# A change to a kernel

A Trainium2 kernel in raw Bass for eight cores. Each change is traced through the code before it is run; then its result is given, and at the end why.

## The inputs

From the reference program:

~~~python
kernel_name = 'mk_flamingo_gated_d2_seqx_r4_b06db5'
~~~

The reference program's inputs, by name, type and shape, before any split over the cores:

~~~text
x: float32 [16, 128, 256]
ctx_1024: float32 [16, 128, 256]
g_xattn: float32 [2]
g_ffn: float32 [2]
L0_xattn_W_Q: float32 [256, 1024]
L0_xattn_W_K: float32 [256, 1024]
L0_xattn_W_V: float32 [256, 1024]
L0_xattn_W_O: float32 [1024, 256]
L0_ffn_gate_w: float32 [32, 256]
L0_ffn_gate_up_w: float32 [32, 256, 256]
L0_ffn_down_w: float32 [32, 256, 128]
L1_xattn_Wq: float32 [256, 256]
L1_xattn_bq: float32 [256]
L1_xattn_Wk: float32 [256, 256]
L1_xattn_bk: float32 [256]
L1_xattn_Wv: float32 [256, 256]
L1_xattn_bv: float32 [256]
L1_ffn_router_w: float32 [4, 256]
L1_ffn_rn_g: float32 [256]
L1_ffn_rn_b: float32 [256]
L1_ffn_w1: float32 [4, 256, 512]
L1_ffn_ln_g: float32 [4, 512]
L1_ffn_ln_b: float32 [4, 512]
L1_ffn_w2: float32 [4, 512, 256]
L1_ffn_on_g: float32 [256]
L1_ffn_on_b: float32 [256]
~~~

## The kernel

This version passes the check below. Parts that the changes do not touch are left out, as marked.

~~~python
from contextlib import ExitStack
import concourse.bass as bass
from concourse import mybir
F32 = mybir.dt.float32
F32R = mybir.dt.float32r
ALU = mybir.AluOpType
ACT = mybir.ActivationFunctionType
AX_X = mybir.AxisListType.X
CORES = 8
P = 128
D = 256
KC = D // P
SEQS, SEQ = 16, 128
TILES = SEQS // CORES
TOK = TILES * SEQ
HEADS, DH = 16, 64
HD = HEADS * DH
CH = HD // P
UH = 8
UNITS = TILES * HEADS // UH
UC = UH // 2
EXPERTS, TOPK, XD = 32, 8, 128
UP = KC * 2 * XD
EW = UP + D
PAIRS = EXPERTS // 2
RAW_SLOTS = 3
SPLIT_SLOTS = 8
WK_PARTS, WQ_PARTS = ((0, 2), (2, 4), (4, 8)), ((0, 4), (4, 8))
H_SLOTS = 3
XA_AT = CH - 4
DENSE_FROM = 22
# ... lines 32 to 34 left out
EPS_LN = 1e-5
EPS_GATE = 1e-8
PASSES = ((0, 0), (0, 1), (1, 0))
NORMS = ([("A", 2)] + [(f"{n}{t}", 1) for n in "BCD" for t in range(TILES)] + [("R", 2)]
         + [(f"H{e}{t}", 1) for e in range(E1) for t in range(TILES)] + [(f"O{t}", 1) for t in range(TILES)])
NORM_NO = {name: n for n, (name, _) in enumerate(NORMS)}
NORM_AT = {name: sum(k for _, k in NORMS[:n]) for n, (name, _) in enumerate(NORMS)}
NORM_TILES = sum(k for _, k in NORMS)
SMALL = {"g": 4, "gate": KC * EXPERTS, "router": KC * E1, "bq": KC, "bk": KC, "rn_g": KC, "rn_b": KC,
         "ln_g": E1 * HC1, "ln_b": E1 * HC1, "bv": D, "on_g": D, "on_b": D}
RING_JOBS = ([f"K{c}" for c in range(CH)] + [f"Q{c}" for c in range(CH)] + [f"V{n}" for n in range(4)]
# ... lines 46 to 48 left out
def program(nc, dram):
    with ExitStack() as stack:
        def sb(name, shape, dt=F32, where=stack):
            return where.enter_context(nc.sbuf_tensor(name, shape, dt))
        def pair(name, shape, where=stack):
            return [sb(f"{name}_hi", shape, F32R, where), sb(f"{name}_lo", shape, F32R, where)]
        def bank(name):
            return stack.enter_context(nc.psum_tensor(name, [P, 512], F32))
        def sems(names):
            return [stack.enter_context(nc.semaphore(n)) for n in names.split()]
# ... lines 59 to 75 left out
        rmean = sb("rmean", [P, TILES])
        ones, warm = sb("ones", [P, P]), sb("warm", [P, 2])
        small = sb("small", [P, sum(SMALL.values())])
        vec, at = {}, 0
# ... lines 80 to 98 left out
            kT, qT = (sb(n, [P, CH, TOK], F32, a) for n in ("kT", "qT"))
            oT_hi = sb("oT_hi", [P, CH, TOK], F32R, a)
            v, vs = (sb(n, [P, TILES, HD], F32, a) for n in ("v", "vs"))
            probs = sb("probs", [P, TILES, HEADS, SEQ], F32, a)
        with ExitStack() as over_a:
            wo_hi = sb("wo_hi", [P, CH, D], F32R, over_a)
            wq_lo, wv_lo = (sb(f"{n}_lo", [P, KC, HD], F32R, over_a) for n in ("wq", "wv"))
            wo_lo = sb("wo_lo", [P, CH, D], F32R, over_a)
            for n in ("kT", "qT"):
                sb(f"under_{n}", [P, CH, TOK], F32, over_a)
            cw = {n: sb(n, [P, KC, D], F32, over_a) for n in ("ak_raw", "av_raw")}
            sb("under_oT", [P, CH * TOK - 2 * KC * D], F32, over_a)
            for n in ("v", "vs"):
                sb(f"under_{n}", [P, TILES, HD], F32, over_a)
            wq_hi, wv_hi = (sb(f"{n}_hi", [P, KC, HD], F32R, over_a) for n in ("wq", "wv"))
        with ExitStack() as over_wq:
            sb("under_wk", [P, KC, HD], F32, over_wq)
            oT_lo = sb("oT_lo", [P, CH, TOK], F32R, over_wq)
        wq, wv, wo_parts, oT_parts = [wq_hi, wq_lo], [wv_hi, wv_lo], [wo_hi, wo_lo], [oT_hi, oT_lo]
        with ExitStack() as d:
            wd_raw = {n: sb(f"{n}_raw", [P, E1, KC * H1], F32, d) for n in ("w1", "w2")}
            w1 = pair("w1", [P, E1, KC * H1], d)
            z = sb("z", [P, 2, TILES, H1], F32, d)
            a32 = sb("a32", [P, 4, 2, TOK], F32, d)
            oacc, xb, oz, out = (sb(n, [P, TILES, D], F32, d) for n in ("oacc", "xb", "oz", "outs"))
            stack.push(d.pop_all())
        with ExitStack() as b:
            moe_raw = sb("moe_raw", [P, RAW_SLOTS, 2, EW], F32, b)
            moe = pair("moe", [P, SPLIT_SLOTS, EW], b)
            silu, h32 = (sb(n, [P, 2, TOK], F32, b) for n in ("silu", "h32"))
            hx = pair("hx", [P, H_SLOTS, TOK], b)
        with ExitStack() as c:
            xcT = sb("xcT", [P, KC, TOK], F32, c)
            cp, cpT = (sb(n, [P, TILES, P], F32, c) for n in ("cp", "cpT"))
            xdT = pair("xdT", [P, KC, TOK], c)
            w2 = pair("w2", [P, E2S, HC1 * D], c)
            ax = pair("ax", [P, 4, 2, TOK], c)
            stack.push(c.pop_all())
        ring = [bank(f"ring{n}") for n in range(2)]
        sc = [bank(f"sc{n}") for n in range(4)]
        py = [bank(f"py{n}") for n in range(2)]
        ctx_in, x_in, wv_in, wo_in, cw_in, aq_in, small_in, wd_in, out_done = sems(
            "ctx_in x_in wv_in wo_in cw_in aq_in small_in wd_in out_done")
        wk_in, wq_in = (sems(" ".join(f"{n}_in{c}" for c, _ in parts)) for n, parts in (("wk", WK_PARTS), ("wq", WQ_PARTS)))
        moe_in = sems(" ".join(f"moe_in{n}" for n in range(RAW_SLOTS)))
        const_done, tg_done, job_done, warm_done = sems("const_done tg_done job_done warm_done")
        st_done, mv_done, ve_done, rstd_done, shift_done, xn_done = sems("st_done mv_done ve_done rstd_done shift_done xn_done")
        ctx_hi, ctx_lo, xa_turned, xa_hi, wv_high, wv_split, wo_high, wo_split, c_hi, c_lo = sems(
            "ctx_high ctx_split xa_turned xa_hi wv_high wv_split wo_high wo_split c_hi c_lo")
        o_hi = sems("o_hi0 o_hi1 o_hi2 o_hi3")
        wq_split = sems("wq_split0 wq_split1")
        wq_high = sems("wq_high0 wq_high1")
        kq_out, xa_out, v_out, s_done, neg_done, exp_done, rinv_done, vs_done, pv_done, o_out, o_done, xa_upd = sems(
            "kq_out xa_out v_out s_done neg_done exp_done rinv_done vs_done pv_done o_out o_done xa_upd")
        xb_hi, xb_lo, gate_hi, gate_lo, blog_done, bex_done, b_step, share_done = sems(
            "xb_hi xb_lo gate_hi gate_lo blog_done bex_done b_step share_done")
        whi_done, wlo_done, g_done, u_done, silu_done, h32_done, hhi_done, hlo_done, down_done, y_done = sems(
            "whi_done wlo_done g_done u_done silu_done h32_done hhi_done hlo_done down_done y_done")
        ckv_out, bq_done, xc_out, cs_done, cneg_done, cexp_done, cinv_done, coef_done, cp_out, cu_done, xc_upd = sems(
            "ckv_out bq_done xc_out cs_done cneg_done cexp_done cinv_done coef_done cp_out cu_done xc_upd")
        wd_hi, wd_lo, xd_hi, xd_lo, rscaled_done, rg_hi, rg_lo, rsum_done, rmean_done, rshift_done, dlogits_done, dlog_done, dex_done, d_step = sems(
            "wd_hi wd_lo xd_hi xd_lo rscaled_done rg_hi rg_lo rsum_done rmean_done rshift_done dlogits_done dlog_done dex_done d_step")
        w2_hi, w2_lo, ax_hi, ax_lo, hid_done, z_done, a32_done, second_done, oacc_done, fold_done, oz_done, out_ready = sems(
            "w2_high w2_split ax_high ax_split hid_done z_done a32_done second_done oacc_done fold_done oz_done out_ready")
        job_no = {name: n for n, name in enumerate(RING_JOBS)}
        taken = {f"K{c}": (kq_out, c + 1) for c in range(CH)} | {f"Q{c}": (kq_out, CH + c + 1) for c in range(CH)}
        taken |= {f"V{n}": (v_out, n + 1) for n in range(4)} | {"XB0": (xb_lo, 1), "XB1": (xb_lo, 2)}
        taken |= {"CK0": (ckv_out, 1), "CK1": (ckv_out, 2), "CM0": (ckv_out, 3), "CM1": (ckv_out, 4), "CV0": (ckv_out, 5), "CV1": (ckv_out, 6), "RS": (rsum_done, 1), "LG": (blog_done, 1), "L": (dlogits_done, TILES)}
        for t in range(TILES):
            taken |= {f"XC{t}": (xc_out, t + 1), f"CP{t}": (cp_out, t + 1),
                      f"XD{t}": (xd_lo, t + 1)}
        taken |= {f"Z{e}{h}": (a32_done, 4 * e + 2 * h + 2) for e in range(E1) for h in range(2)}
        def bank_of(name):
            return ring[job_no[name] % 2]
        def done_value(name):
            return job_no[name] + 1
        def at_tile(t):
            return slice(t * P, t * P + P)
        def query_part(n):
            return slice(None), slice(None), slice(WQ_PARTS[n][0] * P, WQ_PARTS[n][1] * P)
        def attended_bank(u):
            return sc[0] if u == UNITS - 1 else py[0]
        def second_bank(e, t):
            return sc[0][:, 0:D] if (e, t) == (E1 - 1, 1) else py[e % 2][:, t * D:t * D + D]
        def down_bank(e, t):
            return (*py, *ring)[(e + t * (e == EXPERTS - 1)) % 4][:, t * D:t * D + D]
        def unit(u):
            return u * UH // HEADS, u * UC % CH
        CONSTS = 4
        block = stack.enter_context(nc.Block())
        @block.sync
        def _(sp):
            for name, parts, sem in (("wk", WK_PARTS, wk_in), ("wq", WQ_PARTS, wq_in)):
                for (c0, c1), landed in zip(parts, sem):
                    sp.dma_start(w[name][:, :, c0 * P:c1 * P], dram[name][:, :, c0 * P:c1 * P]).then_inc(landed, 16)
                    if landed is wk_in[1]:
                        sp.dma_start(x[:, :, :], dram["x"]).then_inc(x_in, 16)
            sp.dma_start(small[:, :], dram["small"]).then_inc(small_in, 16)
            sp.dma_start(w["wv"][:, :, :], dram["wv"]).then_inc(wv_in, 16)
            sp.dma_start(wo[:, :, :], dram["wo"]).then_inc(wo_in, 16)
            for n in cw:
                sp.dma_start(cw[n][:, :, :], dram[n.removesuffix("_raw")]).then_inc(cw_in, 16)
            sp.dma_start(aq[:, :, :], dram["aq"]).then_inc(aq_in, 16)
            for p in range(PAIRS):
                if p >= RAW_SLOTS:
                    sp.wait_ge(wlo_done, 2 * (p - RAW_SLOTS) + 2)
                sp.dma_start(moe_raw[:, p % RAW_SLOTS, :, :], dram["moe"][p, :, :, :]).then_inc(moe_in[p % RAW_SLOTS], 16)
                if p == RAW_SLOTS + 3:
                    sp.wait_ge(o_done, TILES)
                    for n in ("w1", "w2"):
                        sp.dma_start(wd_raw[n][:, :, :], dram[n]).then_inc(wd_in, 16)
            for t in range(TILES):
                sp.wait_ge(out_ready, t + 1)
                sp.dma_start(dram["out"][:, t, :], out[:, t, :]).then_inc(out_done, 16)
            sp.wait_ge(out_done, 16 * TILES)
        @block.gpsimd
        def _(pool):
            pool.memset(ones[:, :], 1.0).then_inc(const_done, 1)
            pool.memset(ident[:, :], 0.0).then_inc(const_done, 1)
            pool.memset(neghalf[:, :], -0.5).then_inc(const_done, 1)
# ... lines 219 to 221 left out
            def rsqrt(name):
                pool.wait_ge(ve_done, NORM_NO[name] + 1)
                n, k = NORM_AT[name], dict(NORMS)[name]
                pool.tensor_tensor(rstd[:, n:n + k], ve[:, n:n + k], neghalf[:, 0:k], ALU.pow).then_inc(rstd_done, 1)
            def weights_lo(e):
                pool.wait_ge(whi_done, e + 1)
                s = e % SPLIT_SLOTS
                pool.tensor_tensor(moe[1][:, s, :], moe_raw[:, e // 2 % RAW_SLOTS, e % 2, :], moe[0][:, s, :].bitcast(F32),
                                   ALU.subtract).then_inc(wlo_done, 1)
            def dense_lo(e):
                pool.wait_ge(wd_hi, e + 1)
                pool.tensor_tensor(w1[1][:, e, :], wd_raw["w1"][:, e, :], w1[0][:, e, :].bitcast(F32), ALU.subtract).then_inc(wd_lo, 1)
# ... lines 234 to 248 left out
            def second_lo(e):
                pool.wait_ge(w2_hi, e + 1)
                pool.tensor_tensor(w2[1][:, e, :], wd_raw["w2"][:, e, :], w2[0][:, e, :].bitcast(F32), ALU.subtract).then_inc(w2_lo, 1)
# ... lines 252 to 259 left out
        def _(act):
            act.dma_start(ctxT[:, :, :], dram["ctxT"]).then_inc(ctx_in, 16)
            def weights_hi(e):
                act.wait_ge(moe_in[e // 2 % RAW_SLOTS], 16 * (e // 2 // RAW_SLOTS + 1))
                if e >= SPLIT_SLOTS:
                    act.wait_ge(down_done, TILES * (e - SPLIT_SLOTS + 1))
                act.activation(moe[0][:, e % SPLIT_SLOTS, :], moe_raw[:, e // 2 % RAW_SLOTS, e % 2, :], ACT.Copy).then_inc(whi_done, 1)
            def exps(u):
                b, c0 = unit(u)
                act.wait_ge(neg_done, u + 1)
                for j in range(2):
                    for c in range(UC):
                        ins = act.activation(probs[:, b, 2 * (c0 + c) + j, :], sc[2 * (u % 2) + j][:, at_tile(c)], ACT.Exp,
                                             bias=neg[:, u, c, j:j + 1], accum_out=sums[:, u, c, j:j + 1])
                ins.then_inc(exp_done, 1)
            def x_hi(name, dst, t, sem):
                act.wait_ge(job_done, done_value(name))
                act.activation(dst[0][:, :, at_tile(t)], bank_of(name)[:, 0:D].rearrange("p (k n) -> p k n", k=KC),
                               ACT.Copy).then_inc(sem, 1)
            for c in range(CH):
                if c == CH - 2:
                    act.wait_ge(wq_in[1], 16)
                    act.activation(wq[0][query_part(1)], w["wq"][query_part(1)], ACT.Copy).then_inc(wq_high[1], 1)
                if c == XA_AT:
                    act.wait_ge(xa_turned, 1)
                    act.activation(xaT[0][:, :, :], sc[0][:, :].rearrange("p (k n) -> p k n", k=KC), ACT.Copy).then_inc(xa_hi, 1)
                act.wait_ge(job_done, done_value(f"K{c}"))
                act.activation(kT[:, c, :], bank_of(f"K{c}")[:, 0:TOK], ACT.Copy).then_inc(kq_out, 1)
            for c in range(CH):
                act.wait_ge(job_done, done_value(f"Q{c}"))
                act.activation(qT[:, c, :], bank_of(f"Q{c}")[:, 0:TOK], ACT.Copy, scale=DH ** -0.5).then_inc(kq_out, 1)
            act.wait_ge(small_in, 16)
            act.activation(tg[:, :], graw, ACT.Tanh).then_inc(tg_done, 1)
            act.activation(gate[0][:, :, :], gate_raw, ACT.Copy).then_inc(gate_hi, 1)
            ahead = iter(range(SPLIT_SLOTS))
            for u in range(UNITS):
                if u == 0:
                    weights_hi(next(ahead))
                    weights_hi(next(ahead))
                if u == 2:
                    act.wait_ge(job_done, done_value("V3"))
                exps(u)
            act.wait_ge(const_done, CONSTS)
            act.activation(warm[:, 0:1], neghalf[:, 0:1], ACT.Silu).then_inc(warm_done, 1)
            weights_hi(next(ahead))
            for u in range(UNITS // 2, UNITS):
                b, c0 = unit(u)
                act.wait_ge(pv_done, u + 1)
                act.activation(oT_parts[0][:, c0:c0 + UC, at_tile(b)], attended_bank(u)[:, :].rearrange("p (c n) -> p c n", c=UC),
                               ACT.Copy).then_inc(o_hi[u], 1)
            for e in ahead:
                weights_hi(e)
            for t in range(TILES):
                x_hi(f"XB{t}", xbT, t, xb_hi)
            for e in range(EXPERTS):
                act.wait_ge(g_done, e + 1)
                if e >= 2:
                    act.wait_ge(h32_done, e - 1)
                act.activation(silu[:, e % 2, :], sc[e % 2][:, 0:TOK], ACT.Silu).then_inc(silu_done, 1)
                if e + SPLIT_SLOTS - 2 >= SPLIT_SLOTS and e + SPLIT_SLOTS - 2 < EXPERTS:
                    weights_hi(e + SPLIT_SLOTS - 2)
                act.wait_ge(h32_done, e + 1)
                if e >= H_SLOTS:
                    act.wait_ge(down_done, TILES * (e - H_SLOTS + 1))
                act.activation(hx[0][:, e % H_SLOTS, :], h32[:, e % 2, :], ACT.Copy).then_inc(hhi_done, 1)
                if e == 1:
                    act.wait_ge(blog_done, 1)
                    act.activation(bex[:, :, :], blog[:, :, :], ACT.Exp).then_inc(bex_done, 1)
                if 0 <= e - DENSE_FROM < E1:
                    n = e - DENSE_FROM
                    act.wait_ge(wd_in, 32)
                    act.activation(w1[0][:, n, :], wd_raw["w1"][:, n, :], ACT.Copy).then_inc(wd_hi, 1)
            act.activation(warm[:, 1:2], neghalf[:, 0:1], ACT.Exp).then_inc(warm_done, 1)
            def second_hi(e):
                act.wait_ge(down_done, TILES * EXPERTS)
                act.activation(w2[0][:, e, :], wd_raw["w2"][:, e, :], ACT.Copy).then_inc(w2_hi, 1)
            second_hi(0)
            second_hi(1)
            for t in range(TILES):
                act.wait_ge(job_done, done_value(f"XC{t}"))
                act.activation(xcT[:, :, at_tile(t)], bank_of(f"XC{t}")[:, 0:D].rearrange("p (k n) -> p k n", k=KC),
                               ACT.Copy).then_inc(xc_out, 1)
            for t in range(TILES):
                act.wait_ge(cneg_done, t + 1)
                act.activation(cp[:, t, :], sc[t][:, 0:P], ACT.Exp, bias=cneg[:, t:t + 1],
                               accum_out=csums[:, t:t + 1]).then_inc(cexp_done, 1)
            for t in range(TILES):
                act.wait_ge(job_done, done_value(f"CP{t}"))
                act.activation(cpT[:, t, :], bank_of(f"CP{t}")[:, 0:P], ACT.Copy).then_inc(cp_out, 1)
            second_hi(2)
            for t in range(TILES):
                x_hi(f"XD{t}", xdT, t, xd_hi)
            def normalise(e):
                for t in range(TILES):
                    n, at = e * TILES + t, NORM_AT[f"H{e}{t}"]
                    act.wait_ge(shift_done, n + 1)
                    if e >= 2:
                        act.wait_ge(job_done, done_value(f"Z{e - 2}1"))
                    act.activation(z[:, e % 2, t, :], sc[n % 4][:, :], ACT.Identity, scale=rstd[:, at:at + 1],
                                   bias=shift[:, at:at + 1]).then_inc(z_done, 1)
            def relu(e):
                for h in range(2):
                    name, n = f"Z{e}{h}", 2 * e + h
                    act.wait_ge(job_done, done_value(name))
                    if n >= 4:
                        act.wait_ge(ax_lo, n - 3)
                    for c in range(2):
                        k = e * HC1 + 2 * h + c
                        act.activation(a32[:, n % 4, c, :], bank_of(name)[:, c * TOK:c * TOK + TOK], ACT.Relu,
                                       scale=vec["ln_g"][:, k:k + 1], bias=vec["ln_b"][:, k:k + 1]).then_inc(a32_done, 1)
# ... lines 370 to 378 left out
        def _(dve):
            def moments(name, src, ready=None):
                n, k = NORM_AT[name], dict(NORMS)[name]
                for t in range(k):
                    if ready is not None:
                        dve.wait_ge(*ready(t))
                    dve.bn_stats(stats[:, n + t, :], src(t)).then_inc(st_done, 1)
                for t in range(k):
                    dve.wait_ge(st_done, n + t + 1)
                    dve.bn_aggr(mv[:, n + t, :], stats[:, n + t, :]).then_inc(mv_done, 1)
                dve.wait_ge(mv_done, n + k)
                dve.tensor_scalar(ve[:, n:n + k], mv[:, n:n + k, 1], EPS_LN, None, ALU.add).then_inc(ve_done, 1)
            def normed(name, dst, src, sem):
                dve.wait_ge(rstd_done, NORM_NO[name] + 1)
                for t in range(dict(NORMS)[name]):
                    n = NORM_AT[name] + t
                    dve.tensor_scalar(dst(t), src(t), mv[:, n, 0:1], rstd[:, n:n + 1], ALU.subtract, ALU.mult).then_inc(sem, 1)
            def x_lo(name, src, t, hi, lo, dst):
                dve.wait_ge(hi, t + 1)
                dve.tensor_tensor(dst[1][:, :, at_tile(t)], src, dst[0][:, :, at_tile(t)].bitcast(F32), ALU.subtract).then_inc(lo, 1)
            def halves(name):
                return bank_of(name)[:, 0:D].rearrange("p (k n) -> p k n", k=KC)
            dve.memset(dex[:, :, :], -1.0).then_inc(d_step, 1)
            dve.wait_ge(x_in, 16)
            moments("A", lambda t: x[:, t, :])
            normed("A", lambda t: xn[:, t, :], lambda t: x[:, t, :], xn_done)
            def query_weights_lo(n):
                at = query_part(n)
                dve.wait_ge(wq_high[n], 1)
                dve.tensor_tensor(wq[1][at], w["wq"][at], wq[0][at].bitcast(F32), ALU.subtract).then_inc(wq_split[n], 1)
# ... lines 409 to 411 left out
            dve.wait_ge(xa_hi, 1)
            dve.tensor_tensor(xaT[1][:, :, :], sc[0][:, :].rearrange("p (k n) -> p k n", k=KC), xaT[0][:, :, :].bitcast(F32),
                              ALU.subtract).then_inc(xa_out, 1)
            query_weights_lo(1)
# ... lines 416 to 423 left out
            def c_weights_split():
                dve.wait_ge(cw_in, 16 * len(cw))
                for n, (parts, raw) in enumerate(((ak, cw["ak_raw"]), (av, cw["av_raw"]))):
                    dve.tensor_copy(parts[0][:, :, :], raw[:, :, :]).then_inc(c_hi, 1)
                    dve.wait_ge(c_hi, n + 1)
                    dve.tensor_tensor(parts[1][:, :, :], raw[:, :, :], parts[0][:, :, :].bitcast(F32), ALU.subtract).then_inc(c_lo, 1)
            def minus_max(u):
                dve.wait_ge(s_done, u + 1)
                for j in range(2):
                    ins = dve.tensor_reduce(neg[:, u, :, j], sc[2 * (u % 2) + j][:, :].rearrange("p (c n) -> p c n", c=UC), AX_X,
                                            ALU.max, negate=True)
                ins.then_inc(neg_done, 1)
            def values_out(n):
                t, half = n // 2, n % 2
                dve.wait_ge(job_done, done_value(f"V{n}"))
                dve.tensor_copy(v[:, t, half * 512:half * 512 + 512], bank_of(f"V{n}")[:, :]).then_inc(v_out, 1)
            def scale_values(u):
                b, c0 = unit(u)
                dve.wait_ge(exp_done, u + 1)
                dve.reciprocal(rinv[:, u, :, :], sums[:, u, :, :]).then_inc(rinv_done, 1)
                dve.wait_ge(rinv_done, u + 1)
                dve.wait_ge(v_out, u + 1)
                at = slice(c0 * P, (c0 + UC) * P)
                dve.tensor_tensor(vs[:, b, at].rearrange("p (h n) -> p h n", h=UH), v[:, b, at].rearrange("p (h n) -> p h n", h=UH),
                                  rinv[:, u, :, :].rearrange("p c j -> p (c j)").unsqueeze(2).broadcast_to([P, UH, DH]),
                                  ALU.mult).then_inc(vs_done, 1)
            def attended_out(u):
                b, c0 = unit(u)
                at = (slice(None), slice(c0, c0 + UC), at_tile(b))
                values = attended_bank(u)[:, :].rearrange("p (c n) -> p c n", c=UC)
                if b == 0:
                    dve.wait_ge(pv_done, u + 1)
                    dve.tensor_copy(oT_parts[0][at], values).then_inc(o_hi[u], 1)
                dve.wait_ge(o_hi[u], 1)
                dve.tensor_tensor(oT_parts[1][at], values, oT_parts[0][at].bitcast(F32), ALU.subtract).then_inc(o_out, 1)
            def add_attention(b):
                dve.wait_ge(o_done, b + 1)
                dve.scalar_tensor_tensor(x[:, b, :], py[1][:, b * D:b * D + D], tg[:, 0:1], x[:, b, :],
                                         ALU.mult, ALU.add).then_inc(xa_upd, 1)
                moments(f"B{b}", lambda _: x[:, b, :], lambda _: (xa_upd, b + 1))
            def c_keys(c):
                dve.wait_ge(job_done, done_value(f"CK{c}"))
                dve.tensor_scalar(ckT[:, c, :], bank_of(f"CK{c}")[:, 0:TOK], vec["bk"][:, c:c + 1], None, ALU.add).then_inc(ckv_out, 1)
            def c_queries_keys(c):
                dve.wait_ge(job_done, done_value(f"CM{c}"))
                dve.tensor_scalar(cmT[:, c, :], bank_of(f"CM{c}")[:, 0:TOK], D ** -0.5, None, ALU.mult).then_inc(ckv_out, 1)
            def c_values(t):
                dve.wait_ge(job_done, done_value(f"CV{t}"))
                dve.tensor_tensor(cv[:, t, :], bank_of(f"CV{t}")[:, 0:D], vec["bv"], ALU.add).then_inc(ckv_out, 1)
            def x_b(b):
                normed(f"B{b}", lambda _: xn[:, b, :], lambda _: x[:, b, :], xn_done)
            dve.wait_ge(small_in, 16)
            c_weights_split()
            for n, by in enumerate(("rn_g", "rn_b")):
                dve.tensor_tensor(rscaled[:, :, n, :], router, vec[by].unsqueeze(2).broadcast_to([P, KC, E1]), ALU.mult
                                  ).then_inc(rscaled_done, 1)
            dve.wait_ge(rscaled_done, 2)
# ... lines 481 to 484 left out
            for n in ("on_g", "on_b"):
                dve.tensor_scalar(vec[n], vec[n], tg[:, 3:4], None, ALU.mult).then_inc(fold_done, 1)
            dve.wait_ge(gate_hi, 1)
            dve.tensor_tensor(gate[1][:, :, :], gate_raw, gate[0][:, :, :].bitcast(F32), ALU.subtract).then_inc(gate_lo, 1)
            dve.tensor_scalar(bq_wide[:, :, :], vec["bq"].unsqueeze(2).broadcast_to([P, KC, P]), D ** -0.5, None, ALU.mult
                              ).then_inc(bq_done, 1)
            minus_max(0)
# ... lines 492 to 520 left out
            def step(ins, sem=b_step):
                steps[0] += 1
                ins.then_inc(sem, 1)
                dve.wait_ge(sem, steps[0])
            def over(a, n):
                return a[:, :].unsqueeze(2).broadcast_to([P, TILES, n])
            def routing():
                dve.wait_ge(job_done, done_value("LG"))
                logits = bank_of("LG")[:, 0:TILES * EXPERTS].rearrange("p (t e) -> p t e", e=EXPERTS)
                step(dve.tensor_reduce(bneg[:, :], logits, AX_X, ALU.max, negate=True))
                dve.tensor_tensor(blog[:, :, :], logits, over(bneg, EXPERTS), ALU.add).then_inc(blog_done, 1)
            def largest():
                dve.wait_ge(bex_done, 1)
                for t in range(TILES):
                    ins = dve.max(btop[:, t, :], bex[:, t, :])
                step(ins)
                for t in range(TILES):
                    ins = dve.match_replace(brest[:, t, :], btop[:, t, :], bex[:, t, :], -1.0)
                step(ins)
            def over_sum():
                step(dve.tensor_reduce(btotal[:, :], btop[:, :, :], AX_X, ALU.add))
                step(dve.reciprocal(binv[:, :], btotal[:, :]))
                step(dve.tensor_scalar(binv[:, :], binv[:, :], tg[:, 2:3], None, ALU.mult))
            def shares():
                step(dve.scalar_tensor_tensor(share[:, :, :], brest[:, :, :], 0.0, bex[:, :, :], ALU.is_lt, ALU.mult))
                step(dve.tensor_tensor(share[:, :, :], share[:, :, :], over(binv, EXPERTS), ALU.mult))
            def add_expert(e, t):
                dve.wait_ge(down_done, TILES * e + (t + 1 if e == EXPERTS - 1 else TILES))
                if e:
                    dve.wait_ge(y_done, TILES * (e - 1) + t + 1)
                dve.scalar_tensor_tensor(x[:, t, :], down_bank(e, t), share[:, t, e:e + 1], x[:, t, :],
                                         ALU.mult, ALU.add).then_inc(y_done, 1)
            for e in range(EXPERTS):
                dve.wait_ge(silu_done, e + 1)
                dve.wait_ge(u_done, e + 1)
                if e >= 2:
                    dve.wait_ge(hlo_done, e - 1)
                dve.tensor_tensor(h32[:, e % 2, :], silu[:, e % 2, :], sc[2 + e % 2][:, 0:TOK], ALU.mult).then_inc(h32_done, 1)
                if e == 2:
                    largest()
                elif e == 3:
                    shares()
                elif e == 4:
                    add_expert(0, 1)
                elif e == 5:
                    add_expert(2, 0)
                elif e == EXPERTS - 1:
                    add_expert(e - 1, 0)
                elif e > 5:
                    add_expert(e - 3, 1)
                dve.wait_ge(hhi_done, e + 1)
                dve.tensor_tensor(hx[1][:, e % H_SLOTS, :], h32[:, e % 2, :], hx[0][:, e % H_SLOTS, :].bitcast(F32),
                                  ALU.subtract).then_inc(hlo_done, 1)
                if e == 0:
                    routing()
                elif e == 2:
                    over_sum()
                elif e == 3:
                    add_expert(0, 0)
                elif e == 4:
                    add_expert(1, 0)
                    add_expert(1, 1)
                elif e == 5:
                    add_expert(2, 1)
                    add_expert(3, 0)
                elif e == EXPERTS - 1:
                    add_expert(e - 1, 1)
                elif e > 5:
                    add_expert(e - 2, 0)
                if e == EXPERTS - 2:
                    add_expert(e - 2, 1)
                    add_expert(e - 1, 0)
                    add_expert(e - 1, 1)
            for t in range(TILES):
                add_expert(EXPERTS - 1, t)
            for t in range(TILES):
                moments(f"C{t}", lambda _: x[:, t, :], lambda _: (y_done, TILES * (EXPERTS - 1) + t + 1))
            for t in range(TILES):
                normed(f"C{t}", lambda _: xn[:, t, :], lambda _: x[:, t, :], xn_done)
            for t in range(TILES):
                dve.wait_ge(cs_done, t + 1)
                dve.tensor_reduce(cneg[:, t:t + 1], sc[t][:, 0:P], AX_X, ALU.max, negate=True).then_inc(cneg_done, 1)
            for t in range(TILES):
                dve.wait_ge(cexp_done, t + 1)
                dve.reciprocal(cinv[:, t:t + 1], csums[:, t:t + 1]).then_inc(cinv_done, 1)
                dve.wait_ge(cinv_done, t + 1)
                dve.tensor_scalar(coef[:, t:t + 1], cinv[:, t:t + 1], tg[:, 1:2], None, ALU.mult).then_inc(coef_done, 1)
            for t in range(TILES):
                dve.wait_ge(coef_done, t + 1)
                dve.wait_ge(cu_done, t + 1)
                dve.scalar_tensor_tensor(x[:, t, :], py[t][:, 0:D], coef[:, t:t + 1], x[:, t, :],
                                         ALU.mult, ALU.add).then_inc(xc_upd, 1)
                moments(f"D{t}", lambda _: x[:, t, :], lambda _: (xc_upd, t + 1))
            for t in range(TILES):
# ... lines 615 to 618 left out
            def hidden_moments(e):
                for t in range(TILES):
                    n = e * TILES + t
                    moments(f"H{e}{t}", lambda _: sc[n % 4][:, :], lambda _: (hid_done, n + 1))
            def hidden_shift(e):
                for t in range(TILES):
                    n = NORM_AT[f"H{e}{t}"]
                    dve.wait_ge(rstd_done, NORM_NO[f"H{e}{t}"] + 1)
                    dve.scalar_tensor_tensor(shift[:, n:n + 1], mv[:, n, 0:1], -1.0, rstd[:, n:n + 1], ALU.mult, ALU.mult
                                             ).then_inc(shift_done, 1)
            hidden_moments(0)
# ... lines 630 to 635 left out
            dve.wait_ge(rstd_done, NORM_NO["R"] + 1)
            dve.scalar_tensor_tensor(rmean[:, :], mv[:, r:r + TILES, 0], -1.0, rstd[:, r:r + TILES], ALU.mult, ALU.mult
                                     ).then_inc(rmean_done, 1)
            dve.wait_ge(rmean_done, 1)
            for t in range(TILES):
                dve.scalar_tensor_tensor(rshift[:, t, :], rsums[:, 0, :], rmean[:, t:t + 1], rsums[:, 1, :], ALU.mult, ALU.add
                                         ).then_inc(rshift_done, 1)
            hidden_shift(1)
            dve.wait_ge(rshift_done, TILES)
            dve.wait_ge(job_done, done_value("L"))
            for t in range(TILES):
                dve.scalar_tensor_tensor(dlogits[:, t, :], bank_of("L")[:, t * E1:t * E1 + E1], rstd[:, r + t:r + t + 1],
                                         rshift[:, t, :], ALU.mult, ALU.add).then_inc(dlogits_done, 1)
            dve.wait_ge(dlogits_done, TILES)
            steps[0] = 1
            step(dve.tensor_reduce(dneg[:, :], dlogits[:, :, :], AX_X, ALU.max, negate=True), d_step)
            dve.tensor_tensor(dlog[:, :, 0:E1], dlogits[:, :, :], over(dneg, E1), ALU.add).then_inc(dlog_done, 1)
            dve.wait_ge(dex_done, 1)
# ... lines 654 to 661 left out
            step(dve.tensor_reduce(dtop2[:, :], dtop[:, :, 0:2], AX_X, ALU.add), d_step)
            step(dve.scalar_tensor_tensor(dden[:, :], dz[:, :], EPS_GATE, dtop2[:, :], ALU.mult, ALU.add), d_step)
            step(dve.reciprocal(dinv[:, :], dden[:, :]), d_step)
            step(dve.scalar_tensor_tensor(dw[:, :, :], drest[:, :, 0:E1], 0.0, dex[:, :, 0:E1], ALU.is_lt, ALU.mult), d_step)
            step(dve.tensor_tensor(dw[:, :, :], dw[:, :, :], over(dinv, E1), ALU.mult), d_step)
            def add_second(e, tiles=range(TILES)):
                for t in tiles:
                    dve.wait_ge(second_done, 2 * e + (t + 1 if e == E1 - 1 else 2))
                    if e:
                        dve.wait_ge(oacc_done, TILES * (e - 1) + t + 1)
                    y = second_bank(e, t)
                    if e == 0:
                        ins = dve.tensor_scalar(oacc[:, t, :], y, dw[:, t, e:e + 1], None, ALU.mult)
                    else:
                        ins = dve.scalar_tensor_tensor(oacc[:, t, :], y, dw[:, t, e:e + 1], oacc[:, t, :], ALU.mult, ALU.add)
                    ins.then_inc(oacc_done, 1)
            def hidden_split(e):
                for n in (2 * e, 2 * e + 1):
                    s = n % 4
                    dve.wait_ge(a32_done, 2 * n + 2)
                    if n >= 4:
                        dve.wait_ge(second_done, n - 3)
                    dve.tensor_copy(ax[0][:, s, :, :], a32[:, s, :, :]).then_inc(ax_hi, 1)
                    dve.wait_ge(ax_hi, n + 1)
                    dve.tensor_tensor(ax[1][:, s, :, :], a32[:, s, :, :], ax[0][:, s, :, :].bitcast(F32), ALU.subtract).then_inc(ax_lo, 1)
# ... lines 687 to 694 left out
            add_second(1)
            add_second(2)
            dve.wait_ge(fold_done, 3)
            for t in range(TILES):
                n = NORM_AT[f"O{t}"]
                add_second(E1 - 1, (t,))
                moments(f"O{t}", lambda _: oacc[:, t, :], lambda _: (oacc_done, TILES * (E1 - 1) + t + 1))
                dve.scalar_tensor_tensor(oz[:, t, :], oacc[:, t, :], mv[:, n, 0:1], vec["on_g"],
                                         ALU.subtract, ALU.mult).then_inc(oz_done, 1)
                dve.wait_ge(rstd_done, NORM_NO[f"O{t}"] + 1)
                dve.wait_ge(oz_done, t + 1)
                dve.scalar_tensor_tensor(out[:, t, :], oz[:, t, :], rstd[:, n:n + 1], xb[:, t, :], ALU.mult, ALU.add).then_inc(out_ready, 1)
        @block.tensor
        def _(pe):
            def turn(name):
                n = job_no[name]
                if n >= 2:
                    pe.wait_ge(*taken[RING_JOBS[n - 2]])
                return bank_of(name)
            def product32(out, stationary, moving, chunks):
                for k in range(chunks):
                    ins = pe.matmul(out, stationary(k), moving(k), start=k == 0, stop=k == chunks - 1)
                return ins
            def product(out, stationary, moving, chunks):
                for k in range(chunks):
                    for n, (p, q) in enumerate(PASSES):
                        ins = pe.matmul(out, stationary(p, k), moving(q, k), start=k == 0 and n == 0,
                                        stop=k == chunks - 1 and n == 2)
                return ins
            def keep_warm(n):
                for _ in range(n):
                    pe.matmul(sc[3][:, 0:P], ones[:, :], ones[:, :], start=True, stop=True)
            def transposed(name, src, t):
                out = turn(name)
                for k in range(KC):
                    ins = pe.transpose(out[:, at_tile(k)], src[:, t, k * P:k * P + P], ident[:, :])
                ins.then_inc(job_done, 1)
            pe.wait_ge(const_done, 1)
            keep_warm(8)
            pe.wait_ge(ctx_in, 16)
            def keys(c):
                for (c0, _), landed in zip(WK_PARTS, wk_in):
                    if c == c0:
                        pe.wait_ge(landed, 16)
                product32(turn(f"K{c}")[:, 0:TOK], lambda k: w["wk"][:, k, c * P:c * P + P], lambda k: ctxT[:, k, :],
                          KC).then_inc(job_done, 1)
            for c in range(XA_AT):
                keys(c)
            pe.wait_ge(const_done, CONSTS)
            pe.wait_ge(xn_done, TILES)
            out = sc[0]
            for k in range(KC):
                for t in range(TILES):
                    ins = pe.transpose(out[:, k * TOK + t * P:k * TOK + t * P + P], xn[:, t, k * P:k * P + P], ident[:, :])
            ins.then_inc(xa_turned, 1)
            for c in range(XA_AT, CH):
                keys(c)
            pe.wait_ge(xa_out, 1)
            for c in range(CH):
                for n, (c0, _) in enumerate(WQ_PARTS):
                    if c == c0:
# ... lines 756 to 758 left out
            def scores(u):
                b, c0 = unit(u)
                pe.wait_ge(kq_out, CH + c0 + UC)
                if u >= 2:
                    pe.wait_ge(exp_done, u - 1)
                for c in range(UC):
                    for j in range(2):
                        lanes = slice(DH * j, DH * j + DH)
                        ins = pe.matmul(sc[2 * (u % 2) + j][:, at_tile(c)], kT[lanes, c0 + c, at_tile(b)], qT[lanes, c0 + c, at_tile(b)],
                                        start=True, stop=True)
                ins.then_inc(s_done, 1)
            def values(n):
                t, half = n // 2, n % 2
                product(turn(f"V{n}")[:, :], lambda p, k: ctx[p][:, k, at_tile(t)], lambda q, k: wv[q][:, k, half * 512:half * 512 + 512],
                        KC).then_inc(job_done, 1)
            def attended(u):
                b, c0 = unit(u)
                pe.wait_ge(vs_done, u + 1)
                if 0 < u < UNITS - 1:
                    pe.wait_ge(o_out, u)
                for c in range(UC):
                    for j in range(2):
                        h = 2 * (c0 + c) + j
                        ins = pe.matmul(attended_bank(u)[DH * j:DH * j + DH, at_tile(c)], vs[:, b, h * DH:h * DH + DH], probs[:, b, h, :],
                                        start=True, stop=True)
                ins.then_inc(pv_done, 1)
            def outs(b):
                if b:
                    pe.wait_ge(xa_upd, b)
                for c in range(CH):
                    if c % UC == 0:
                        pe.wait_ge(o_out, 2 * b + c // UC + 1)
                    for n, (p, q) in enumerate(PASSES):
                        ins = pe.matmul(py[1][:, b * D:b * D + D], oT_parts[p][:, c, at_tile(b)], wo_parts[q][:, c, :],
                                        start=c == 0 and n == 0, stop=c == CH - 1 and n == 2)
                ins.then_inc(o_done, 1)
            def c_keys(c):
                product(turn(f"CK{c}")[:, 0:TOK], lambda p, k: ak[p][:, k, c * P:c * P + P], lambda q, k: ctx[q][:, k, :],
                        KC).then_inc(job_done, 1)
            def c_queries_keys(c):
                out = turn(f"CM{c}")
                pe.wait_ge(ckv_out, KC)
                product32(out[:, 0:TOK], lambda k: aq[:, k, c * P:c * P + P], lambda k: ckT[:, k, :], KC).then_inc(job_done, 1)
# ... lines 802 to 819 left out
            pe.wait_ge(aq_in, 16)
            c_queries_keys(0)
            def x_b(t):
                pe.wait_ge(xn_done, NORM_AT[f"B{t}"] + 1)
                transposed(f"XB{t}", xn, t)
            def c_values(t):
                product(turn(f"CV{t}")[:, 0:D], lambda p, k: ctx[p][:, k, at_tile(t)], lambda q, k: av[q][:, k, :], KC).then_inc(job_done, 1)
            outs(1)
            c_queries_keys(1)
            x_b(0)
            out = turn("RS")
            pe.wait_ge(rscaled_done, 2)
            product32(out[:, 0:2 * E1], lambda k: ones[:, :], lambda k: rscaled[:, k, :, :].rearrange("p n e -> p (n e)"),
                      KC).then_inc(job_done, 1)
            c_values(0)
            keep_warm(2)
            x_b(1)
            c_values(1)
            pe.wait_ge(xb_lo, TILES)
            def router_logits():
                out = turn("LG")
                pe.wait_ge(gate_lo, 1)
                for t in range(TILES):
                    ins = product(out[:, t * EXPERTS:t * EXPERTS + EXPERTS], lambda p, k: xbT[p][:, k, at_tile(t)],
                                  lambda q, k: gate[q][:, k, :], KC)
                ins.then_inc(job_done, 1)
            def gate_up(e):
                pe.wait_ge(wlo_done, e + 1)
                s = e % SPLIT_SLOTS
                if e >= 2:
                    pe.wait_ge(h32_done, e - 1)
                for half, out, sem in ((0, sc[e % 2], g_done), (1, sc[2 + e % 2], u_done)):
                    product(out[:, 0:TOK], lambda p, k: moe[p][:, s, (2 * k + half) * XD:(2 * k + half) * XD + XD],
                            lambda q, k: xbT[q][:, k, :], KC).then_inc(sem, 1)
            def down(e):
                s = e % SPLIT_SLOTS
                pe.wait_ge(hlo_done, e + 1)
                if e >= 4:
                    pe.wait_ge(y_done, TILES * (e - 3))
                elif e >= 2:
                    pe.wait_ge(*taken["CV1"])
                    pe.wait_ge(*taken["LG"])
                for t in range(TILES):
                    if e == EXPERTS - 1 and t:
                        pe.wait_ge(y_done, TILES * (e - 2))
                    product(down_bank(e, t), lambda p, _: hx[p][:, e % H_SLOTS, at_tile(t)],
                            lambda q, _: moe[q][:, s, UP:EW], 1).then_inc(down_done, 1)
            for e in range(EXPERTS):
                gate_up(e)
                if e == 0:
                    router_logits()
                if 2 <= e < EXPERTS - 1:
                    down(e - 2)
                if e >= EXPERTS - 2:
                    down(e - 1)
            pe.wait_ge(h32_done, EXPERTS)
            keep_warm(1)
            down(EXPERTS - 1)
            keep_warm(2)
            pe.wait_ge(bq_done, 1)
            pe.wait_ge(ckv_out, 6)
            for t in range(TILES):
                for k in range(KC):
                    pe.matmul(sc[t][:, 0:P], bq_wide[:, k, :], ckT[:, k, at_tile(t)], start=k == 0, stop=False)
            keep_warm(5)
            for t in range(TILES):
                pe.wait_ge(xn_done, NORM_AT[f"C{t}"] + 1)
                transposed(f"XC{t}", xn, t)
            for t in range(TILES):
                pe.wait_ge(xc_out, t + 1)
                for k in range(KC):
                    ins = pe.matmul(sc[t][:, 0:P], xcT[:, k, at_tile(t)], cmT[:, k, at_tile(t)], start=False, stop=k == KC - 1)
                ins.then_inc(cs_done, 1)
            keep_warm(2)
            for t in range(TILES):
                out = turn(f"CP{t}")
                pe.wait_ge(cexp_done, t + 1)
                pe.transpose(out[:, 0:P], cp[:, t, :], ident[:, :]).then_inc(job_done, 1)
            for t in range(TILES):
                pe.wait_ge(cp_out, t + 1)
                pe.matmul(py[t][:, 0:D], cpT[:, t, :], cv[:, t, :], start=True, stop=True).then_inc(cu_done, 1)
            keep_warm(9)
            for t in range(TILES):
                pe.wait_ge(xn_done, NORM_AT[f"D{t}"] + 1)
                transposed(f"XD{t}", xn, t)
            def hidden(e):
                for t in range(TILES):
                    n = e * TILES + t
                    if e == 0:
                        pe.wait_ge(xd_lo, t + 1)
                    pe.wait_ge(wd_lo, e + 1)
                    if n >= 4:
                        pe.wait_ge(z_done, n - 3)
                    product(sc[n % 4][:, :], lambda p, k: xdT[p][:, k, at_tile(t)], lambda q, k: w1[q][:, e, k * H1:k * H1 + H1],
                            KC).then_inc(hid_done, 1)
            def turned(e):
                for h in range(2):
                    out = turn(f"Z{e}{h}")
                    for t in range(TILES):
                        pe.wait_ge(z_done, TILES * e + t + 1)
                        for c in range(2):
                            at = (2 * h + c) * P
                            ins = pe.transpose(out[:, c * TOK + t * P:c * TOK + t * P + P], z[:, e % 2, t, at:at + P], ident[:, :])
                    ins.then_inc(job_done, 1)
            def second(e):
                if e >= 2:
                    pe.wait_ge(oacc_done, TILES * (e - 1))
                for c in range(HC1):
# ... lines 928 to 932 left out
                    for t in range(TILES):
                        for k, (p, q) in enumerate(PASSES):
                            ins = pe.matmul(second_bank(e, t), ax[p][:, n % 4, c % 2, at_tile(t)], w2[q][:, e, c * D:c * D + D],
                                            start=c == 0 and t == 0 and k == 0, stop=c == HC1 - 1 and k == len(PASSES) - 1,
                                            skip_group_check=True)
                    if c % 2:
                        ins.then_inc(second_done, 1)
            def second_last():
                e = E1 - 1
                pe.wait_ge(oacc_done, TILES * (e - 1))
                for t in range(TILES):
                    for c in range(HC1):
                        n = 2 * e + c // 2
                        pe.wait_ge(a32_done, 2 * n + c % 2 + 1)
                        ins = pe.matmul(second_bank(e, t), a32[:, n % 4, c % 2, at_tile(t)], wd_raw["w2"][:, e, c * D:c * D + D],
                                        start=c == 0, stop=c == HC1 - 1)
                    ins.then_inc(second_done, 1)
            keep_warm(2)
            hidden(0)
            hidden(1)
# ... lines 953 to 967 left out
def kernel(**inputs):
# ... lines 969 to 971 left out
    def rows(a):
        a = np.asarray(a)
        return a.reshape(-1, P, *a.shape[1:]).swapaxes(0, 1)
    x, ctx = (np.asarray(inputs[n]).reshape(CORES, TOK, D) for n in ("x", "ctx_1024"))
    every, small = {}, {"g": np.concatenate([inputs["g_xattn"], inputs["g_ffn"]])}
# ... lines 977 to 998 left out
    for core in range(CORES):
# ... lines 1000 to 1002 left out
    dram = {n: nc.dram_tensor(n, a.shape, F32, kind="ExternalInput").ap() for n, a in maps[0].items()}
    dram = {n.removeprefix("in_"): a for n, a in dram.items()}
    dram["out"] = nc.dram_tensor("out", (P, TILES, D), F32, kind="ExternalOutput").ap()
    program(nc, dram)
    results = run_bass_kernel_spmd(nc, maps, core_ids=list(range(CORES))).results
    return np.concatenate([r["out"].swapaxes(0, 1) for r in results])
~~~

## The check

Each version is built for the chip and then run in the instruction-level simulator with its race detector on. The run must end, and the outputs must be finite and agree with the reference within bounds. A version can fail by a data race, a semaphore race, a deadlock, NaN or inf, wrong values, a read of memory that it has not written, or a refusal by the build. The simulator fills memory that was never written with NaN and refuses most reads of bytes that still belong to an earlier tile.

## Change 1, to the kernel above

~~~diff
--- before.py
+++ after.py
@@ -125,7 +125,7 @@
         with ExitStack() as b:
             moe_raw = sb("moe_raw", [P, RAW_SLOTS, 2, EW], F32, b)
             moe = pair("moe", [P, SPLIT_SLOTS, EW], b)
-            silu, h32 = (sb(n, [P, 2, TOK], F32, b) for n in ("silu", "h32"))
+            silu = sb("silu", [P, 2, TOK], F32, b)
             hx = pair("hx", [P, H_SLOTS, TOK], b)
         with ExitStack() as c:
             xcT = sb("xcT", [P, KC, TOK], F32, c)
@@ -180,6 +180,8 @@
             return sc[0] if u == UNITS - 1 else py[0]
         def second_bank(e, t):
             return sc[0][:, 0:D] if (e, t) == (E1 - 1, 1) else py[e % 2][:, t * D:t * D + D]
+        def h_bank(e):
+            return sc[e % 2][:, TOK:2 * TOK]
         def down_bank(e, t):
             return (*py, *ring)[(e + t * (e == EXPERTS - 1)) % 4][:, t * D:t * D + D]
         def unit(u):
@@ -321,7 +323,7 @@
                 act.wait_ge(h32_done, e + 1)
                 if e >= H_SLOTS:
                     act.wait_ge(down_done, TILES * (e - H_SLOTS + 1))
-                act.activation(hx[0][:, e % H_SLOTS, :], h32[:, e % 2, :], ACT.Copy).then_inc(hhi_done, 1)
+                act.activation(hx[0][:, e % H_SLOTS, :], h_bank(e), ACT.Copy).then_inc(hhi_done, 1)
                 if e == 1:
                     act.wait_ge(blog_done, 1)
                     act.activation(bex[:, :, :], blog[:, :, :], ACT.Exp).then_inc(bex_done, 1)
@@ -555,7 +557,7 @@
                 dve.wait_ge(u_done, e + 1)
                 if e >= 2:
                     dve.wait_ge(hlo_done, e - 1)
-                dve.tensor_tensor(h32[:, e % 2, :], silu[:, e % 2, :], sc[2 + e % 2][:, 0:TOK], ALU.mult).then_inc(h32_done, 1)
+                dve.tensor_tensor(h_bank(e), silu[:, e % 2, :], sc[2 + e % 2][:, 0:TOK], ALU.mult).then_inc(h32_done, 1)
                 if e == 2:
                     largest()
                 elif e == 3:
@@ -569,7 +571,7 @@
                 elif e > 5:
                     add_expert(e - 3, 1)
                 dve.wait_ge(hhi_done, e + 1)
-                dve.tensor_tensor(hx[1][:, e % H_SLOTS, :], h32[:, e % 2, :], hx[0][:, e % H_SLOTS, :].bitcast(F32),
+                dve.tensor_tensor(hx[1][:, e % H_SLOTS, :], h_bank(e), hx[0][:, e % H_SLOTS, :].bitcast(F32),
                                   ALU.subtract).then_inc(hlo_done, 1)
                 if e == 0:
                     routing()
~~~

### Trace

1. Hunks in order.
 - Allocation: `h32` (SBUF, [P, 2, 256]) goes from stack `b`; `silu` stays, and `hx` starts 2 x 256 x 4 = 2048 bytes lower.
 - New `h_bank(e)` = `sc[e % 2][:, 256:512]`, PSUM.
 - ACT: the `hx[0]` copy reads `h_bank(e)`.
 - DVE: the multiply writes `h_bank(e)`.
 - DVE: the subtract for `hx[1]` reads `h_bank(e)`.
 No semaphore or wait changes.

2. Allocation. Does any use of `h32` survive? The printed uses are the three edited lines; the rest are `h32_done`. Stack `b` shrinks. Stack `c` overlays its start. `moe_raw` takes 3 x 2 x 768 x 4 = 18432 bytes and the `moe` pair 2 x 8 x 768 x 4 = 49152, and both keep their addresses. Only `hx` moves, so that region grows nowhere.

3. Shape and operand rules. A `sc` bank is [P, 512] fp32; columns 256:512 are in bounds, and [P, 256] matches `silu[:, e % 2, :]` and `hx`. The multiply has one PSUM tensor input (`sc[2 + e % 2]`) and an fp32 PSUM output. The subtract has one PSUM input and one SBUF input. The Trainium skill's PSUM page allows VectorE 4-byte writes and at most one PSUM tensor input. Both instructions keep within that.

4. Who writes the bytes before the first read? For e=0, DVE waits `silu_done` 1 and `u_done` 1, writes `sc[0][:, 256:512]`, and increments `h32_done` to 1. ACT waits `h32_done, e + 1` = 1 before its copy; DVE waits `hhi_done` 1 before its subtract. The chain write, copy, subtract is ordered.

5. Is the DVE write into the gate's bank ordered with the gate's own accesses? The matmuls of g(0) end before `g_done` 1, the silu read ends before `silu_done` 1, and DVE waits on the latter. That closes the producer side. ACT's next silu, e=1, reads `sc[1]`, another bank.

6. When does the PE write that bank again? `gate_up(e)` has `pe.wait_ge(h32_done, e - 1)` for e >= 2. At e=2 it waits `h32_done` >= 1, then `product(out[:, 0:TOK], ...)` writes `sc[0][:, 0:256]`. Before, this wait covered the last reader of `sc[0]`: the silu was finished and h32 lay in SBUF. Now the same value 1 also releases ACT's copy out of `sc[0][:, 256:512]`, and DVE's subtract follows on `hhi_done`. Does another PE wait cover those two readers?

7. The other waits around `gate_up(2)`: `wlo_done` 3 concerns weights, split in advance by ACT and Pool (`ahead` fills eight slots). `router_logits` waits `gate_lo` and a ring bank. `down(0)` waits `hlo_done` 1, but the loop calls `gate_up(e)` before `down(e - 2)`, so that wait comes after the writes. Nothing in `gate_up(2)` waits for `hhi_done` 1 or `hlo_done` 1.

8. Middle trip, e=16: `gate_up(16)` waits `h32_done` 15, i.e. h(14) written, and overwrites the gate half of `sc[0]`. The preceding PE call `down(13)` waited `hlo_done` 14, covering h(13) in `sc[1]` only. h(14) is read after `hlo_done` 14 has been reached, and its completion, `hlo_done` 15, is awaited on the PE only in `down(14)`, afterwards. `wlo_done` 17 needs `weights_hi(16)`, issued on ACT in trip 10, so it gives no order. Last trip, e=31: `gate_up(31)` waits `h32_done` 30, h(29); `down(29)`, which waits `hlo_done` 30, was issued in trip e=30 before it. That trip alone is covered.

9. Do disjoint columns make it safe? Data bytes do not overlap, and `start=True` clears bits, not data, so h values would survive a clean ordering. But the PSUM page of the Trainium skill states that a TensorE write and a ScalarE or VectorE access to one bank and quadrant at once collide even on disjoint columns, and gives wrong data for colliding reads. All 128 partitions are used on both sides, so every quadrant is shared.

10. Remaining places. `keep_warm` writes `sc[3]`, never an h bank. The DVE overwrite of h(e-2) by h(e) waits `hlo_done` e-1, which follows the copy through `hhi_done`. The later `sc[t]` matmuls for `bq_wide` come after `down(31)` with its `hlo_done` 32. No waits form a new cycle, as none was added.

11. Forecast: the edit keeps values and shapes intact, but reuses a bank that `h32_done` hands back to the PE. From e=2 to e=30 the gate matmuls are unordered against ACT's copy and DVE's subtract on that bank, and one event releases both the matmuls and the copy. A PSUM bank conflict reported as a data race is expected at `gate_up(2)`. The remaining doubt is whether the detector works by bank or only by bytes.

Verdict before the run: it fails with a data race (chance of passing: 8 in 100).

### Result

The version failed with a data race.

~~~text
PsumBankConflict: PSUM bank conflict (core 0): PE WRITE(sc0) and the earlier Activation READ(sc0) both use PSUM bank 2, partitions 0-31, and nothing orders them: the earlier instruction is Activation instruction #68 and engine PE is only synchronized with Activation instructions through #67.
Prior Instruction I-336 : ACT Activation wait:S[h32_done]>=1 out=[dt.float32r@hx_hi_set:[[768, 128], [1, 256]]] in=[dt.float32@sc0_set+256:[[512, 128], [1, 256]], 0, 1, 0] func=ActivationFunctionType.Copy  update:S[hhi_done]++1
Current Instruction I-1807 :  PE Matmult wait:S[h32_done]>=1 out=[dt.float32@sc0_set:[[512, 128], [1, 256]]] in=[dt.float32r@xbT_hi_set:[[512, 128], [1, 256]], dt.float32r@moe_hi_set+1536:[[6144, 128], [1, 128]]] start_tensor_calc=True stop_tensor_calc=False tile_size=(128, 128) tile_position=(0, 0) 
~~~

## Trying a fix

Steps 6 to 9 found it: I-1807, in `gate_up(2)`, and Activation I-336 both wait `h32_done` 1, and both use `sc0`. A repair can hold each gate product until `hlo_done` e - 1. The existing wait is the one place that covers both readers, since the subtract follows `hhi_done`.

~~~diff
--- before.py
+++ after.py
@@ -850,5 +850,5 @@
                 s = e % SPLIT_SLOTS
                 if e >= 2:
-                    pe.wait_ge(h32_done, e - 1)
+                    pe.wait_ge(hlo_done, e - 1)
                 for half, out, sem in ((0, sc[e % 2], g_done), (1, sc[2 + e % 2], u_done)):
                     product(out[:, 0:TOK], lambda p, k: moe[p][:, s, (2 * k + half) * XD:(2 * k + half) * XD + XD],
~~~

The subtract for h(e - 2) follows the copy, the multiply and the silu, so `hlo_done` e - 1 covers every reader of both banks. The new risk is a cycle: trip e - 2 may need `down(e - 4)` for `weights_hi`, and `add_expert` needs nothing later, and all of these precede `gate_up(e)` on PE. Allocation is unchanged by the patch. A simulator rule about the vector write into a matmul bank is the small remaining doubt. Chance of passing: 91 in 100.

The patched version passed the check.

The run confirms that `hlo_done` e - 1 orders the gate product behind both readers; the patched version was not run on a chip. The patch cures the fault. It gives up the overlap of `gate_up(e)` with the copy and subtract of h(e - 2). "The one place that covers both readers" is too strong: issuing `down(e - 2)`, with its `hlo_done` wait, ahead of `gate_up(e)` would order them too.

## Why change 1 failed

The deciding rule is on the Trainium skill's PSUM page: a TensorE write overlapping a ScalarE read in one bank and quadrant collides even at disjoint columns, and the read mostly returns wrong data. In the kernel before the change h32 lay in SBUF, so `h32_done` came after the last PSUM reads of the gate and up banks. After the change the copy and the subtract still read the gate's bank when `h32_done` has already released `gate_up(e)`. On a chip the collision error would be raised whenever the two overlap, and the copy could read wrong values; the version was not run on one.

The trace in hindsight. The forecast was right. Steps 6, 7 and 9 decided it and hold. Step 8's order of h(14) after `hlo_done` 14 rests on DVE queue order, since the multiply itself waits only for 13; the finding does not need it. The result settles step 11's doubt: the detector goes by bank, not bytes. The message names ACT's copy only; the subtract's conflict with the PE follows from the code but was not reported. The patched version passed, and no second fault showed.

To carry over. When an intermediate moves from SBUF into spare columns of a matmul's PSUM bank, recheck the waits in front of the next matmul into that bank. That wait or another must order the matmul after every reader of the moved data in a quadrant that it writes, not only after the data's write, because the conflict is by bank and quadrant.
